# A change to a kernel

A Trainium2 kernel in raw Bass. Each change is traced through the code before it is run; then its result is given, and at the end why.

## The inputs

From the reference program:

~~~python
kernel_name = 'mk_macaron_d1_jaxref_r8_187b8b'
~~~

The reference program's inputs, by name, type and shape:

~~~text
L0_attn_x: float32 [4, 1024, 128]
L0_attn_Wq: float32 [128, 128]
L0_attn_Wk: float32 [128, 128]
L0_attn_Wv: float32 [128, 128]
L0_attn_Wo: float32 [128, 128]
L0_ffn_wqkv: float32 [2, 128, 1536]
L0_ffn_q_scale: float32 [2, 64]
L0_ffn_k_scale: float32 [2, 64]
L0_ffn_wo: float32 [2, 512, 128]
L0_ffn_ln_g: float32 [2, 128]
L0_ffn_ln_b: float32 [2, 128]
L0_ffn_w1: float32 [2, 128, 682]
L0_ffn_b1: float32 [2, 682]
L0_ffn_w2: float32 [2, 341, 128]
L0_ffn_b2: float32 [2, 128]
~~~

## The kernel

This version passes the check below. Parts that the changes do not touch are left out, as marked.

~~~python
from contextlib import ExitStack
import numpy as np
import concourse.bass as bass
from concourse import mybir
F32 = mybir.dt.float32
BF16 = mybir.dt.bfloat16
I32 = mybir.dt.int32
ALU = mybir.AluOpType
ACT = mybir.ActivationFunctionType
AX = mybir.AxisListType.X
P = 128
B, S = 4, 1024
NT = S // P
TOK = B * S
FH, FD = 8, 64
INNER = FH * FD
PAIRS = FH // 2
WIN = 64
UNITS = 2 * PAIRS
DEPTH = 2
HID = 341
CH = 3
CHN = [min(P, HID - P * j) for j in range(CH)]
GH, GD = 16, 8
STACK = 96
LN_EPS = 1e-5
ROOT_BITS = 0x5f3759df
BLOCKS = 8
CW = TOK // BLOCKS
HEADS = B * GH
TURN = 4
CHUNKS = [(i, c) for i in range(NT) for c in range(1 + i // 4)]
VW = GD + 1
class Count:
    def __init__(self, sem, per, by=1, first=1):
        self.sem, self.per, self.by, self.first = sem, per, by, first
    def at(self, layer, n, c):
        return (layer * NT + n) * (self.per * self.by) + (self.first + c * self.by)
def need(eng, count, layer, n, c):
    v = count.at(layer, n, c)
    if not isinstance(v, int) or v > count.first:
        eng.wait_ge(count.sem, v)
def program(nc, x, wqkv, qkscale, wo, w1, w2, cols, rope_cos, rope_sin, bandmask, identb_d, identf_d,
            gw, g_cos, g_sin, causal, stack_tail, out):
    ctx = ExitStack()
    with ctx:
        def sb(name, shape, dt=F32):
            return ctx.enter_context(nc.sbuf_tensor(name, shape, dt))
        def sem(name):
            return ctx.enter_context(nc.semaphore(name))
# ... lines 51 to 93 left out
        ps = [ctx.enter_context(nc.psum_tensor(f"ps{i}", [P, 2, 512], F32)) for i in range(2)]
        psr = ctx.enter_context(nc.psum_tensor("psr", [P, 4, 512], F32))
# ... lines 96 to 101 left out
        parts = [t[:].rearrange("p a u k -> p (a u k)").bitcast(BF16)[:, 0:6 * CW].rearrange("p (a j t) -> p a j t", a=2, j=3)
                 for t in (pr, prT)]
        kst, qst = [t[:].rearrange("p a u k -> p (a u k)").bitcast(BF16).rearrange("p (u t) -> p u t", u=TURN)
                    for t in (pr, prT)]
        v_all = y_att[:].rearrange("p b t -> p (b t)")[:, 4:4 + TOK]
        o_all = y_mid[:].rearrange("p b t -> p (b t)")[:, 4:4 + TOK]
        pT = [t1[:, 0, :], t1[:, 1, 0:896], t2[:, 0, 0:768], t2[:, 1, 0:640],
              qkn[:, 0, 0:512], qkn[:, 0, 512:896], qkn[:, 1, 0:256], qkn[:, 1, 256:384]]
        acc = psr[:, 2:4, :]
        acc_sb = sqk
        causal_s = sb("causal_s", [P, 2, P], BF16)
        vh = sb("vh", [P, 2, NT, VW])
# ... lines 114 to 119 left out
        scratch = nc.dram_tensor("scratch", (2, HEADS, 3, GD, S), BF16, kind="Internal").ap()
# ... lines 121 to 186 left out
        N_MEMSET = 12
# ... lines 188 to 198 left out
        gparts_out = [sem(f"gparts_out{u}") for u in range(2)]
        st_in = [sem(f"st_in{u}") for u in range(TURN)]
        tail_in = sem("tail_in")
        p1_ps = one("p1_ps", len(CHUNKS))
# ... lines 203 to 209 left out
        nT_sb = one("nT_sb", 1)
        nT_in = [sem(f"nT_in{u}") for u in range(TURN)]
        p2_ps = one("p2_ps", NT)
        p2_exp = one("p2_exp", NT)
        vh_done = one("vh_done", 1)
        pv_ps = one("pv_ps", 2)
        acc_done = one("acc_done", 1)
        fin_ps = one("fin_ps", 1)
        osum_done = one("osum_done", 1)
        orec_done = one("orec_done", 1)
# ... lines 220 to 226 left out
        credits = {
# ... lines 228 to 230 left out
            "scalar": [sq_done, qkt_sb, pt_sb, o2_sb, v_sb, exp_done, hq_done, lnv_done, rstd_done,
                       gelu_done, p2_exp, acc_done],
            "tensor": [qk_ps, v_ps, qkt_ps, pt_ps, o2_ps, s_ps, wo_ps, mean_ps, var_ps, g_ps, a_ps, w2_ps,
                       p1_ps, nT_ps, p2_ps, pv_ps, fin_ps],
            "gpsimd": [t2_done, p_norm],
        }
        def steps(eng, step, layer0):
            for lay in range(layer0, layer0 + DEPTH):
                for n in range(2):
                    step((layer0, lay, n))
                with eng.Fori(2, NT - 1) as n:
                    step((layer0, lay, n))
                step((layer0, lay, NT - 1))
            for n in range(2):
                step((layer0, layer0 + DEPTH, n))
        def back(cur, d):
            layer0, lay, n = cur
            if not isinstance(n, int):
                return lay, n - d
            t = (lay - layer0) * NT + n - d
            return (layer0 + t // NT, t % NT) if 0 <= t < DEPTH * NT else None
        def item(cur, s, lag):
            return (back(cur, 0), s - lag) if s >= lag else (back(cur, 1), s - lag + B)
        def head_steps(eng, step):
            for i in range(TURN):
                step(i, i)
            with eng.Fori(1, HEADS // TURN) as g:
                for u in range(TURN):
                    step(g * TURN + u, u)
            for u in range(3):
                step(HEADS + u, u)
        def live(i, back):
            return not isinstance(i, int) or back <= i < HEADS + back
        def ring1(i, u):
            jobs = [("max", i, c) for c in range(len(CHUNKS))] if live(i, 0) else []
            if live(i, 1):
                jobs.insert(8, ("nT", i - 1, 0))
            first = (u + 1) % 2 if not isinstance(i, int) or i else 0
            return [(*job, (first + n) % 2) for n, job in enumerate(jobs)]
        def ring1_free(eng, i, jobs, n):
            if n < 2:
                kind, head, c = "max", i - 1, len(CHUNKS) - 2 + n
                if isinstance(head, int) and head < 0:
                    return
            else:
                kind, head, c, _ = jobs[n - 2]
            need(eng, p1_max if kind == "max" else nT_sb, 0, head, c + 1)
        def ring2(i, u):
            jobs = [("exp", i - 2, kt) for kt in range(NT)] if live(i, 2) else []
            if live(i, 3):
                jobs.insert(4, ("fin", i - 3, 0))
            first = (u + 1) % 2 if not isinstance(i, int) or i > 2 else 0
            return [(*job, (first + n) % 2) for n, job in enumerate(jobs)]
        def ring2_free(eng, i, jobs, n):
            if n < 2:
                kind, head, c = "exp", i - 3, NT - 2 + n
                if isinstance(head, int) and head < 0:
                    return
            else:
                kind, head, c, _ = jobs[n - 2]
            need(eng, p2_exp if kind == "exp" else osum_done, 0, head, c + 1)
        RING = [(s, kind, i) for s in range(B) for kind, i in (("qkt", 0), ("qkt", 1), ("pt", 0), ("pt", 1), ("o2", 0), ("o2", 1))]
        RING_LAG = {"qkt": 1, "pt": 2, "o2": 2}
        RING_FREE = {"qkt": qkt_sb, "pt": pt_sb, "o2": o2_sb}
        def bank_of(s, kind, i):
            return RING.index((s, kind, i)) % 3
        def ring_free(eng, cur, s, kind, i):
            at = RING.index((s, kind, i))
            for places in range(3, 3 * len(RING), 3):
                gone, j = divmod(len(RING) - 1 - at + places, len(RING))
                slot, kind_j, i_j = RING[len(RING) - 1 - j]
                lag = RING_LAG[kind_j]
                tile = back(cur, gone + (slot < lag))
                if tile is not None:
                    need(eng, RING_FREE[kind_j], *tile, 2 * ((slot - lag) % B) + i_j + 1)
                    return
        SHARED = [("v", 0, 0, v_sb), ("g", 0, 2, gelu_done), ("g", 1, 2, gelu_done), ("g", 2, 2, gelu_done),
# ... lines 308 to 311 left out
        def shared_free(eng, cur, name, number=0):
            at = [job[:2] for job in SHARED].index((name, number))
            for places in range(1, 3 * len(SHARED)):
                gone, j = divmod(len(SHARED) - 1 - at + places, len(SHARED))
                _, number_j, d, frees = SHARED[len(SHARED) - 1 - j]
                tile = back(cur, gone + d)
                if tile is not None:
                    need(eng, frees, *tile, number_j + 1)
                    return
        block = ctx.enter_context(nc.Block())
        def turn_at(i, u, per, first):
            if isinstance(i, int):
                return (i // TURN) * per + first
            return (i - u) * (per // TURN) + first
        @block.sync
        def _(sp):
# ... lines 328 to 337 left out
            def load_attention(lay):
                l = lay % DEPTH
                if lay == DEPTH:
                    sp.wait_ge(w_ps, NT)
                need(sp, v_ps, lay, 0, 0)
                need(sp, qk_ps, lay, 0, 0)
                sp.dma_start(wqkv_s[:], wqkv[l]).then_inc(wqkv_in, 16)
                need(sp, tab_scaled, lay, 0, 0)
                sp.dma_start(scl[:], qkscale[l]).then_inc(scl_in, 16)
            def load_wo(lay):
                need(sp, wo_ps, lay, 0, 0)
                sp.dma_start(wo_s[:], wo[lay % DEPTH].rearrange("(j p) n -> p j n", p=P)).then_inc(wo_in, 16)
            def load_mlp(lay):
                l = lay % DEPTH
                need(sp, a_ps, lay, 0, 0)
                sp.dma_start(w1_s[:], w1[l]).then_inc(w1_in, 16)
                need(sp, w2_ps, lay, 0, 0)
                sp.dma_start(w2_s[:, 0:2, :], w2[l, 0:2 * P, :].rearrange("(j p) n -> p j n", p=P)).then_inc(w2_in, 16)
                sp.dma_start(w2_s[0:CHN[2], 2, :], w2[l, 2 * P:HID, :]).then_inc(w2_in, 16)
                need(sp, yo_done, lay, 0, 0)
                sp.dma_start(cols_s[:], cols[l]).then_inc(w2_in, 16)
            def step(cur):
                layer0, lay, n = cur
                if lay > layer0 and lay < layer0 + DEPTH and isinstance(n, int) and n == 0:
                    load_attention(lay)
                for s in range(B):
                    if back(cur, 0) is not None:
                        tile = back(cur, 0)
                        need(sp, v_sb, *tile, s + 1)
                        sp.dma_start(vprev[WIN:P, s, :], vown[0:WIN, s, :]).then_inc(v_hi[s].sem, 16)
                    tile, b = item(cur, s, 2)
                    if tile is not None:
                        need(sp, o2_ps, *tile, 2 * b + 2)
                        sp.dma_start(vprev[0:WIN, b, :], vown[WIN:P, b, :]).then_inc(v_lo[b].sem, 16)
                if lay > layer0 and lay < layer0 + DEPTH and isinstance(n, int) and n < 2:
                    (load_wo, load_mlp)[n](lay)
            sp.wait_ge(memsets, N_MEMSET)
# ... lines 375 to 394 left out
            for u in range(2):
                sp.wait_ge(gparts_out[u], 96 * (B + 1))
            for u in range(TURN):
                sp.dma_start(kst[3 * 3 * GD:STACK, u, :], stack_tail[0]).then_inc(tail_in, 16)
            def load_stacks(i, u):
                need(sp, pv_ps, 0, i - TURN + 1, 0) if live(i, TURN) else None
                src = scratch[0, bass.ds(i, 1), :, :, :].rearrange("o j d t -> (o j d) t").unsqueeze(0)
                sp.dma_start(qst[0:9 * GD, u, :], src.broadcast_to([3, 3 * GD, S])).then_inc(st_in[u], 16)
                sp.dma_start(qst[9 * GD:STACK, u, :], stack_tail[1]).then_inc(st_in[u], 16)
                for j in range(3):
                    sp.dma_start(kst[3 * GD * j:3 * GD * (j + 1), u, :],
                                 scratch[1, bass.ds(i, 1), j, :, :].broadcast_to([3, GD, S])).then_inc(st_in[u], 16)
            def store_max(i, u):
                need(sp, nT_sb, 0, i, 1)
                sp.dma_start(qst[9 * GD:9 * GD + 3, u, :], nT[:, u % 2, :]).then_inc(nT_in[u], 16)
            def head_step(i, u):
                if live(i, 0):
                    load_stacks(i, u)
                if live(i, 2):
                    store_max(i - 2, (u - 2) % TURN)
            for i in range(TURN):
                head_step(i, i)
            with sp.Fori(1, HEADS // TURN) as g:
                for u in range(TURN):
                    head_step(g * TURN + u, u)
            for i in range(HEADS, HEADS + 2):
                head_step(i, i % TURN)
            load_attention(DEPTH)
            load_wo(DEPTH)
# ... lines 424 to 432 left out
        def _(pe):
# ... lines 434 to 444 left out
            def norm(k, src):
                base = 1 + k * BLOCKS
                with pe.Fori(0, BLOCKS // 2) as i:
                    for u in range(2):
                        pe.wait_ge(n_cen, base + 2 * i)
                        pe.matmul(ps_qk[:, u, :], ones[:], src[:, bass.ds((2 * i + u) * CW, CW)],
                                  start=True, stop=True).then_inc(n_mean, 1)
                    for u in range(2):
                        pe.wait_ge(n_sq, k * BLOCKS + 2 * i + u + 1)
                        pe.matmul(ps_s[:, u, :], ones[:], t1[:, u, 0:CW], start=True, stop=True).then_inc(n_var, 1)
            xf = xT[:, :, :].rearrange("p b t -> p (b t)")
            def step(cur):
                tile0, tile1, tile2 = (back(cur, d) for d in range(3))
                def project_v(s):
                    shared_free(pe, cur, "v", s)
                    pe.matmul(psm[:], hs[:, s, :], wqkv_s[:, 2 * INNER:], start=True, stop=True).then_inc(v_ps.sem, 1)
                def project_qk(s):
                    if s == 0:
                        if isinstance(tile0[1], int) and tile0[1] == 0:
                            pe.wait_ge(wqkv_in, 16 * (tile0[0] + 1))
                        need(pe, hs_ready, *tile0, 2)
                    need(pe, qkn_done, *tile0, s)
                    for j in range(2):
                        last = pe.matmul(ps_qk[:, j, :], hs[:, s, :], wqkv_s[:, j * INNER:(j + 1) * INNER],
                                         start=True, stop=True)
                    last.then_inc(qk_ps.sem, 1)
                def turn_qk(s):
                    tile, b = item(cur, s, 1)
                    if tile is None:
                        return
                    need(pe, rot_done, *tile, b + 1)
                    for j in range(2):
                        ring_free(pe, cur, s, "qkt", j)
                        for i in range(PAIRS):
                            last = pe.transpose(psr[:, bank_of(s, "qkt", j), i * P:(i + 1) * P],
                                                t1[:, b % 2, j * INNER + i * P:j * INNER + (i + 1) * P], identf[:])
                        last.then_inc(qkt_ps.sem, 1)
                def scores(s):
# ... lines 483 to 490 left out
                    for j in range(PAIRS):
                        for w in range(2):
                            last = pe.matmul(ps_s[:, j // 2, ((j % 2) * 2 + w) * P:((j % 2) * 2 + w + 1) * P],
                                             qbd[:, b % 2, j, w, :], kT[:, b, j, w * WIN:w * WIN + P],
                                             start=False, stop=(j % 2 == 1 and w == 1), skip_group_check=True)
                    last.then_inc(s_ps.sem, 1)
                def turn_probs(s):
# ... lines 498 to 522 left out
                def gate(j):
                    if tile2 is None:
                        return
                    if j == 0:
                        pe.wait_ge(w1_in, 16 * (tile2[0] + 1))
                        need(pe, hn_done, *tile2, 2)
                    shared_free(pe, cur, "g", j)
                    pe.matmul(psm[0:CHN[j], :], w1_s[:, HID + j * P:HID + j * P + CHN[j]], hn[:],
                              start=True, stop=True).then_inc(g_ps.sem, 1)
                def linear(j):
                    if tile2 is None:
                        return
                    shared_free(pe, cur, "a", j)
                    pe.matmul(psm[0:CHN[j], :], w1_s[:, j * P:j * P + CHN[j]], hn[:],
                              start=True, stop=True).then_inc(a_ps.sem, 1)
                def out_mlp():
                    if tile2 is None:
                        return
                    pe.wait_ge(w2_in, 48 * (tile2[0] + 1))
                    shared_free(pe, cur, "w2")
                    for j in range(CH):
                        last = pe.matmul(psm[:], w2_s[0:CHN[j], j, :], act_t[0:CHN[j], j, :], start=(j == 0), stop=(j == CH - 1))
                    last.then_inc(w2_ps.sem, 1)
                def out_attention():
                    if tile1 is None:
                        return
                    pe.wait_ge(wo_in, 16 * (tile1[0] + 1))
                    need(pe, o2_sb, *tile1, 2 * B)
                    shared_free(pe, cur, "wo")
                    for j in range(PAIRS):
                        last = pe.matmul(psm[:], wo_s[:, j, :], oT[:, j, :, :], start=(j == 0), stop=(j == PAIRS - 1))
                    last.then_inc(wo_ps.sem, 1)
                def mean():
                    if tile1 is None:
                        return
                    need(pe, h1_done, *tile1, 2)
                    shared_free(pe, cur, "mean")
                    pe.matmul(psm[:], ones[:], h1[:], start=True, stop=True).then_inc(mean_ps.sem, 1)
                def variance():
                    if tile1 is None:
                        return
                    need(pe, hq_done, *tile1, 1)
                    shared_free(pe, cur, "var")
                    pe.matmul(psm[:], ones[:], hq[:], start=True, stop=True).then_inc(var_ps.sem, 1)
                for s in range(B):
                    if tile0 is not None:
                        project_qk(s)
                        project_v(s)
                    turn_qk(s)
                    if s == 0:
                        gate(0)
                    if s == 1:
                        linear(0)
                    if s == 2:
                        out_attention()
                    turn_probs(s)
                    if s == 0:
                        gate(1)
                    if s == 1:
                        linear(1)
                    if s == 3:
                        variance()
                    scores(s)
                    if s == 0:
                        gate(2)
                    if s == 1:
                        linear(2)
                    weigh_values(s)
                    if s == 1:
                        out_mlp()
                    if s == 2:
                        mean()
            pe.wait_ge(xt_sb, NT + 2)
            norm(0, xf)
            steps(pe, step, 0)
            need(pe, yo_done, DEPTH, 0, 0)
            norm(1, xf)
            pe.wait_ge(gw_in, 48)
            with pe.Fori(0, B) as b:
                for u in range(2):
                    pe.wait_ge(gz_done, 2 * b + u + 1)
                    pe.wait_ge(grot, 2 * (2 * b + u) + 1)
                    for j in range(2):
                        pe.matmul(ps_qk[:, j, :], gw_s[:, j, :], zs[u], start=True, stop=True)
                    for j in range(2):
                        last = pe.matmul(ps_s[:, j, :], gw_s[:, 2 + j, :], zs[u], start=True, stop=True)
                    last.then_inc(gqk_ps, 1)
                    pe.wait_ge(gv_sb, 2 * b + u + 1)
                    for i in range(4):
                        last = pe.matmul(psr[:, u, i * P:(i + 1) * P], zs[u][:, i * P:(i + 1) * P], gw_s[:, 4, :],
                                         start=True, stop=True)
                    last.then_inc(gv_ps, 1)
            pe.wait_ge(tail_in, 16 * TURN)
            pe.wait_ge(gv_sb, 2 * B + 2)
            pe.wait_ge(grot, 4 * B + 1)
            def max_job(i, u, c, bank):
                t, half = CHUNKS[c]
                lo, hi = half * 512, min((t + 1) * P, (half + 1) * 512)
                diag = hi == (t + 1) * P
                last = pe.matmul(psr[:, bank, 0:hi - lo], qst[0:STACK, u, t * P:(t + 1) * P], kst[0:STACK, u, lo:hi],
                                 start=True, stop=not diag)
                if diag:
                    last = pe.matmul(psr[:, bank, hi - lo - P:hi - lo], identb[:], causal_s[:, 0, :], start=False, stop=True)
                last.then_inc(p1_ps.sem, 1)
            def exp_job(i, u, kt, bank):
                if kt == 0:
                    pe.wait_ge(nT_in[u], turn_at(i, u, 16, 16))
                where = (ps_qk, ps_s)[bank]
                n = S - kt * P
                for lo in range(0, n, 512):
                    hi = min(n, lo + 512)
                    last = pe.matmul(where[:, lo // 512, 0:hi - lo], kst[0:STACK, u, kt * P:(kt + 1) * P],
                                     qst[0:STACK, u, kt * P + lo:kt * P + hi], start=True, stop=lo > 0)
                    if lo == 0:
                        last = pe.matmul(where[:, 0, 0:P], identb[:], causal_s[:, 1, :], start=False, stop=True)
                last.then_inc(p2_ps.sem, 1)
            def products(i, u, part, half):
                if part == 0 and half == 0:
                    need(pe, vh_done, 0, i, 1)
                    pe.wait_ge(zero_done, 1)
                    need(pe, acc_done, 0, i, 0)
                need(pe, p2_exp, 0, i, 4 * part + 4)
                for kt in range(4 * part, 4 * part + 4):
                    lo = max(kt * P, half * 512)
                    c = kt % 4
                    last = pe.matmul(acc[32 * c:32 * c + VW, half, lo - half * 512:512], vh[:, u % 2, kt, :],
                                     pT[kt][:, lo - kt * P:(half + 1) * 512 - kt * P],
                                     start=(part == 0), stop=(part == 1 or half == 0), skip_group_check=True)
                if half == 1:
                    last.then_inc(pv_ps.sem, 1)
            ORDER = "m0 e0 m1 e1 m2 m3 e2 m4 e3 m5 p00 m6 e4 m7 p01 e5 m8 e6 m9 e7 m10 e8 m11 m12 p11".split()
            def head_step(i, u):
                jobs1, jobs2 = ring1(i, u), ring2(i, u)
                if live(i, 0):
                    pe.wait_ge(st_in[u], turn_at(i, u, 80, 80))
                for kind_n in ORDER:
                    n = int(kind_n[1:])
                    if kind_n[0] == "m" and n < len(jobs1):
                        kind, head, c, bank = jobs1[n]
                        ring1_free(pe, i, jobs1, n)
                        if kind == "max":
                            max_job(head, u, c, bank)
                        else:
                            need(pe, n3_done, 0, head, 1)
                            pe.transpose(psr[0:3 * NT, bank, 0:P // 2].bitcast(BF16),
                                         nparts[:, (u - 1) % 2, :, :].rearrange("p j t -> p (j t)"),
                                         identb[:]).then_inc(nT_ps.sem, 1)
                    if kind_n[0] == "e" and n < len(jobs2):
                        kind, head, c, bank = jobs2[n]
                        ring2_free(pe, i, jobs2, n)
                        if kind == "fin":
                            need(pe, acc_done, 0, head, 1)
                            where = (ps_qk, ps_s)[bank]
                            for t in range(NT):
                                last = pe.transpose(where[:, t // 4, (t % 4) * P:(t % 4 + 1) * P],
                                                    acc_sb[:, t * P:(t + 1) * P], identf[:])
                            last.then_inc(fin_ps.sem, 1)
                        else:
                            exp_job(head, (u - 2) % TURN, c, bank)
                    if kind_n[0] == "p" and live(i, 2):
                        products(i - 2, (u - 2) % TURN, n // 10, n % 10)
            head_steps(pe, head_step)
            with pe.Fori(0, NT // 2) as i:
                for u in range(2):
                    pe.wait_ge(w_stage, 2 * i + u + 1)
                    pe.wait_ge(w_tsb, 2 * i + u + 1)
                    for b in range(B):
                        last = pe.transpose(ps_qk[:, u, b * P:(b + 1) * P], t1[:, u, b * P:(b + 1) * P], identf[:])
                    last.then_inc(w_tps, 1)
                    pe.wait_ge(w_tsb, 2 * i + u + 3)
                    pe.wait_ge(w_done, 2 * i + u + 1)
                    pe.matmul(ps_s[:, u, :], gw_s[:, 5, :], t2[:, u, 0:CW], start=True, stop=True).then_inc(w_ps, 1)
            pe.wait_ge(w_done, NT + 2)
            norm(2, xf)
            steps(pe, step, DEPTH)
            with pe.Fori(0, NT // 2) as i:
                for u in range(2):
                    pe.wait_ge(o_stage, 2 * i + u + 1)
                    pe.wait_ge(o_sb, 2 * i + u + 1)
                    for b in range(B):
                        last = pe.transpose(ps_qk[:, u, b * P:(b + 1) * P], prT[:, u, b, :], identf[:])
                    last.then_inc(o_ps, 1)
        @block.vector
        def _(dve):
            for c in credits["vector"]:
                dve.sem_inc(c.sem, 1)
            dve.sem_inc(n_cen, 1)
            dve.sem_inc(n_out, 1)
            for buf in (qbd[:], kT[:], vown[:], vprev[:]):
                dve.memset(buf, 0.0).then_inc(memsets, 1)
            dve.memset(ones[:], 1.0 / P).then_inc(memsets, 1)
            dve.memset(eps[:], LN_EPS).then_inc(memsets, 1)
            for y in (y_in, y_att, y_mid):
                dve.memset(y[:, :, 0:1], 0.0).then_inc(memsets, 1)
            dve.memset(w2_s[:, 2, :], 0.0).then_inc(memsets, 1)
            dve.memset(hs[:], 0.0).then_inc(memsets, 1)
            dve.memset(vh[:, :, :, GD:VW], 1.0).then_inc(memsets, 1)
            dve.wait_ge(memsets, N_MEMSET)
            dve.wait_ge(const_in, 96)
            def norm(k, src, dst, dst_off, dst_row):
                base = 1 + k * BLOCKS
                with dve.Fori(0, BLOCKS // 2) as i:
                    for u in range(2):
                        dve.wait_ge(n_mean, k * BLOCKS + 2 * i + u + 1)
                        dve.wait_ge(n_out, base + 2 * i)
                        dve.tensor_tensor(qkn[:, u, 0:CW], src[:, bass.ds((2 * i + u) * CW, CW)], ps_qk[:, u, :],
                                          ALU.subtract).then_inc(n_cen, 1)
                    for u in range(2):
                        dve.wait_ge(n_rstd, k * BLOCKS + 2 * i + u + 1)
                        dve.wait_ge(n_cen, base + 2 * i + u + 1)
                        dve.tensor_tensor(dst[:, bass.ds(i, 1), 1 + u * CW:1 + (u + 1) * CW].rearrange("p a t -> p (a t)"),
                                          qkn[:, u, 0:CW], t2[:, u, 0:CW], ALU.mult).then_inc(n_out, 1)
            def stage(lay, n):
                y = (y_in, y_mid)[lay % DEPTH]
                dve.wait_ge(v_ps.sem, v_ps.at(lay, n, 0))
                need(dve, qk_ps, lay, n, 0)
                if isinstance(n, int):
                    if lay % DEPTH:
                        need(dve, yo_done, lay - 1, n, 2)
                    else:
                        dve.wait_ge(n_out, 1 + BLOCKS * (2 * (lay // DEPTH) + 1))
                dve.tensor_copy(hs[0:64, :, :], y[0:64, :, bass.ds(n * P + 1, P)]).then_inc(hs_ready.sem, 1)
                dve.tensor_copy(hs[64:P, :, :], y[64:P, :, bass.ds(n * P, P)]).then_inc(hs_ready.sem, 1)
            def scale_tables(lay, n):
                dve.wait_ge(scl_in, 16 * (lay + 1))
                need(dve, t1_done, lay, n, 0)
                need(dve, t2_done, lay, n, 0)
                for i, tab in enumerate((ropec, ropes)):
                    dve.tensor_tensor(rope_n[:, i, :, :], tab[:, bass.ds(n, 1), :, :].rearrange("p o a d -> p (o a) d"),
                                      scl[:, i, :, :], ALU.mult).then_inc(tab_scaled.sem, 1)
            def step(cur):
                ahead, tile0, tile1, tile2 = (back(cur, d) for d in range(-1, 3))
                def sum_reciprocals(s):
                    tile, b = item(cur, s, 2)
                    if tile is None:
                        return
                    need(dve, exp_done, *tile, b + 1)
                    need(dve, p_norm, *tile, b - 1)
                    dve.reciprocal(psum_e[:, b % 2, 1, :], psum_e[:, b % 2, 0, :]).then_inc(rsum_done.sem, 1)
                def carry_keys(s):
                    tile, b = item(cur, s, 1)
                    if tile is None:
                        return
                    need(dve, s_ps, *tile, b - 3)
                    need(dve, qkt_sb, *tile, 2 * (b - B) + 2)
                    dve.tensor_copy(kT[:, b, :, 0:WIN], kT[:, b, :, P:P + WIN]).then_inc(k_carry.sem, 1)
                def squares(s):
                    need(dve, sq_done, *tile0, s + 1)
                    dve.tensor_reduce(ss[:], sqk[:].rearrange("p (h d) -> p h d", d=FD), axis=AX,
                                      op=ALU.add).then_inc(ss_red.sem, 1)
                    need(dve, ss_red, *tile0, s + 1)
                    dve.tensor_scalar(ssc[:], ss[:], 1e-24, None, ALU.max).then_inc(ss_clamp.sem, 1)
                    need(dve, ss_clamp, *tile0, s + 1)
                    dve.tensor_scalar(rn[:, 0, :].bitcast(I32), ssc[:].bitcast(I32), -0.5, float(ROOT_BITS), ALU.mult,
                                      ALU.add).then_inc(rn_guess.sem, 1)
                def newton(s, k):
                    if k == 0:
                        need(dve, rn_guess, *tile0, s + 1)
                    else:
                        need(dve, rn_step, *tile0, 9 * s + 3 * k)
                    dve.tensor_tensor(nw[:, 0, :], rn[:, k, :], rn[:, k, :], ALU.mult).then_inc(rn_step.sem, 1)
# ... lines 784 to 789 left out
                def normalise(s):
                    u = s % 2
                    need(dve, rn_step, *tile0, 9 * s + 9)
                    need(dve, t2_done, *tile0, 2 * s - 2)
                    need(dve, t1_done, *tile0, s - 1)
                    dve.tensor_tensor(qkn[:, u, :].rearrange("p (h d) -> p h d", d=FD),
                                      ps_qk[:].rearrange("p a (h d) -> p (a h) d", d=FD),
                                      rn[:, 3, :].unsqueeze(2).broadcast_to([P, 2 * FH, FD]),
                                      ALU.mult).then_inc(qkn_done.sem, 1)
                def rope_cosines(s):
                    u = s % 2
                    need(dve, qkn_done, *tile0, s + 1)
                    need(dve, tab_scaled, *tile0, 2)
                    need(dve, qkt_ps, *tile0, 2 * (s - 2) + 2)
                    dve.tensor_tensor(t1[:, u, :].rearrange("p (a h d) -> p a h d", a=2, d=FD),
                                      qkn[:, u, :].rearrange("p (a h d) -> p a h d", a=2, d=FD),
                                      rope_n[:, 0, :, :].unsqueeze(2).broadcast_to([P, 2, FH, FD]),
                                      ALU.mult).then_inc(t1_done.sem, 1)
                def rope_sum(s):
                    u = s % 2
                    need(dve, t2_done, *tile0, 2 * s + 2)
                    need(dve, t1_done, *tile0, s + 1)
                    dve.tensor_tensor(t1[:, u, :], t1[:, u, :], t2[:, u, :], ALU.add).then_inc(rot_done.sem, 1)
                def maxima(s):
                    tile, b = item(cur, s, 1)
                    if tile is None:
                        return
                    need(dve, s_ps, *tile, b + 1)
                    need(dve, exp_done, *tile, b - 1)
                    dve.tensor_reduce(nmax[:, b % 2, :], ps_s[:].rearrange("p a (u k) -> p (a u) k", k=P), axis=AX,
                                      op=ALU.max, negate=True).then_inc(max_done.sem, 1)
                def gated(j):
                    if tile2 is None:
                        return
                    need(dve, a_ps, *tile2, j + 1)
                    need(dve, gelu_done, *tile2, j + 1)
                    dve.scalar_tensor_tensor(out=act_t[0:CHN[j], j, :], in0=psm[0:CHN[j], :],
                                             scalar=cols_s[0:CHN[j], j:j + 1], in1=gel[0:CHN[j], j, :],
                                             op0=ALU.add, op1=ALU.mult).then_inc(glu_done.sem, 1)
# ... lines 829 to 858 left out
                def centre():
                    if tile1 is None:
                        return
                    need(dve, mean_ps, *tile1, 1)
                    need(dve, h1_done, *tile1, 2)
                    dve.tensor_tensor(hc[:], h1[:], psm[:], ALU.subtract).then_inc(hc_done.sem, 1)
                def layer_norm():
                    if tile1 is None:
                        return
                    need(dve, rstd_done, *tile1, 1)
                    need(dve, hc_done, *tile1, 1)
                    dve.tensor_tensor(hc[:], hc[:], rstd[:], ALU.mult).then_inc(hn_done.sem, 1)
                    need(dve, hn_done, *tile1, 1)
                    dve.wait_ge(w2_in, 48 * (tile1[0] + 1))
                    dve.tensor_scalar(hn[:], hc[:], cols_s[:, 6:7], cols_s[:, 7:8], ALU.mult,
                                      ALU.add).then_inc(hn_done.sem, 1)
                for s in range(B):
                    sum_reciprocals(s)
                    carry_keys(s)
                    if tile0 is not None:
                        squares(s)
                        newton(s, 0)
                    if s == 0 and tile0 is not None:
                        scale_tables(*tile0)
                    if s == 1:
                        gated(0)
                    if tile0 is not None:
                        newton(s, 1)
                        newton(s, 2)
# ... lines 888 to 890 left out
                    if s == 2:
                        attention_out()
                    if s == 3 and ahead is not None:
                        stage(*ahead)
                    maxima(s)
                    if s == 1:
                        gated(2)
                    if tile0 is not None:
                        rope_cosines(s)
                        rope_sum(s)
# ... lines 901 to 912 left out
            def stage_z(b, u):
                dve.wait_ge(n_out, 1 + 2 * BLOCKS)
                dve.tensor_copy(zs[u].unsqueeze(1), y_in[:, bass.ds(b, 1), 1 + u * CW:1 + (u + 1) * CW]).then_inc(gz_done, 1)
            dve.memset(acc, 0.0).then_inc(zero_done, 1)
            dve.wait_ge(gw_in, 48)
            with dve.Fori(0, B) as b:
# ... lines 919 to 941 left out
            def head_step(i, u):
                if live(i, 2):
                    need(dve, pv_ps, 0, i - 4, 2) if live(i, 4) else None
                    need(dve, vh_done, 0, i - 3, 1) if live(i, 3) else None
                    dve.tensor_scalar(vh[:, u % 2, :, 0:GD], v_all[:, bass.ds((i - 2) * (NT * GD), NT * GD)].rearrange("p (t d) -> p t d", d=GD),
                                      1.0, None, ALU.mult).then_inc(vh_done.sem, 1)
                jobs1 = ring1(i, u)
                if len(jobs1) < 6 and live(i, 1):
                    for k in range(5):
                        split_maxima(i - 1, (u - 1) % 2, k)
                for n, (kind, head, c, bank) in enumerate(jobs1):
                    if kind == "max":
                        t, half = CHUNKS[c]
                        cols_n = min((t + 1) * P, (half + 1) * 512) - half * 512
                        need(dve, p1_ps, 0, head, c + 1)
                        if c == 0 and live(i, 2):
                            need(dve, r1_done, 0, head - 2, 1)
                        dve.tensor_reduce(nm[:, u % 2, half, t:t + 1], psr[:, bank, 0:cols_n], axis=AX, op=ALU.max,
                                          negate=True).then_inc(p1_max.sem, 1)
                        if n < 5 and live(i, 1):
                            split_maxima(i - 1, (u - 1) % 2, n)
                    else:
                        need(dve, nT_ps, 0, head, 1)
                        if live(i, 3):
                            dve.wait_ge(nT_in[(u - 3) % TURN], turn_at(i - 3, (u - 3) % TURN, 16, 16))
                        dve.tensor_copy(nT[:, (u - 1) % 2, :], psr[0:3 * NT, bank, 0:P // 2].bitcast(BF16)).then_inc(nT_sb.sem, 1)
                    if n == 7 and live(i, 3):
                        finish(i - 3, (u - 3) % 2, fin_bank(i, u))
                if len(jobs1) < 6 and live(i, 3):
                    finish(i - 3, (u - 3) % 2, fin_bank(i, u))
            def fin_bank(i, u):
                return [bank for kind, _, _, bank in ring2(i, u) if kind == "fin"][0]
            def split_maxima(head, k, op):
                if op == 0:
                    need(dve, p1_max, 0, head, len(CHUNKS))
                    dve.tensor_tensor(nm[:, k, 0, 4:NT], nm[:, k, 0, 4:NT], nm[:, k, 1, 4:NT], ALU.min).then_inc(nm_done.sem, 1)
                elif op == 1:
                    need(dve, nm_done, 0, head, 1)
                    if live(head, 2):
                        need(dve, nT_ps, 0, head - 1, 0)
                    dve.tensor_copy(nparts[:, k, 0, :], nm[:, k, 0, :]).then_inc(n1_done.sem, 1)
                elif op == 2:
                    need(dve, n1_done, 0, head, 1)
                    dve.tensor_tensor(nres[:, k, :], nm[:, k, 0, :], nparts[:, k, 0, :], ALU.subtract).then_inc(r1_done.sem, 1)
                elif op == 3:
                    need(dve, r1_done, 0, head, 1)
                    dve.tensor_copy(nparts[:, k, 1, :], nres[:, k, :]).then_inc(n2_done.sem, 1)
                else:
                    need(dve, n2_done, 0, head, 1)
                    dve.tensor_tensor(nparts[:, k, 2, :], nres[:, k, :], nparts[:, k, 1, :], ALU.subtract).then_inc(n3_done.sem, 1)
            def finish(head, k, bank):
                where = (ps_qk, ps_s)[bank]
                need(dve, fin_ps, 0, head, 1)
                need(dve, o_done, 0, head, 0)
                dve.tensor_reduce(osum[:, k, :, :],
# ... lines 997 to 1028 left out
        def _(act):
# ... lines 1030 to 1034 left out
            with act.Fori(0, NT // 2) as i:
                for u in range(2):
                    act.wait_ge(xt_ps, 2 * i + u + 3)
                    act.activation(xT[:, :, bass.ds((2 * i + u) * P, P)], ps_qk[:, u, :].rearrange("p (b t) -> p b t", b=B),
                                   ACT.Copy).then_inc(xt_sb, 1)
            def norm(k):
                base = 1 + k * BLOCKS
# ... lines 1042 to 1051 left out
            def step(cur):
                tile0, tile1, tile2 = (back(cur, d) for d in range(3))
                def keep_values(s):
                    if tile0 is None:
                        return
                    need(act, v_ps, *tile0, s + 1)
                    need(act, v_lo[s], *tile0, 1)
                    act.activation(vown[:, s, :], psm[:], ACT.Copy).then_inc(v_sb.sem, 1)
                def keep_outputs(s):
                    tile, b = item(cur, s, 3)
# ... lines 1062 to 1064 left out
                    for h in range(2):
                        bank = psr[:, bank_of((b + 2) % B, "o2", h), :]
                        need(act, o2_ps, *tile, 2 * b + h + 1)
                        for i in range(2):
                            last = act.activation(
                                oT[i * 64:(i + 1) * 64, 2 * h:2 * h + 2, b, :].rearrange("p j (w q) -> p j w q", w=2),
                                bank[i * 64:(i + 1) * 64, :].rearrange("p (j w q) -> p j w q", j=2, w=2)[:, :, :, i * 64:(i + 1) * 64],
                                ACT.Copy)
                        last.then_inc(o2_sb.sem, 1)
                def squares(s):
                    if tile0 is None:
                        return
                    need(act, qk_ps, *tile0, s + 1)
                    need(act, ss_red, *tile0, s)
                    act.activation(sqk[:], ps_qk[:].rearrange("p a c -> p (a c)"), ACT.Square).then_inc(sq_done.sem, 1)
                def keep_qk(s):
                    tile, b = item(cur, s, 1)
                    if tile is None:
                        return
                    need(act, qkt_ps, *tile, 2 * b + 1)
                    need(act, s_ps, *tile, b - 1)
                    for h in range(2):
                        last = act.activation(
                            qbd[h * 64:(h + 1) * 64, b % 2, :, :, h * 64:(h + 1) * 64].rearrange("p j w q -> p (j w) q"),
                            psr[h * 64:(h + 1) * 64, bank_of(s, "qkt", 0), :].rearrange("p (j q) -> p j q", q=64), ACT.Copy)
                    last.then_inc(qkt_sb.sem, 1)
                    need(act, qkt_ps, *tile, 2 * b + 2)
                    need(act, k_carry, *tile, b + 1)
                    act.activation(kT[:, b, :, WIN:WIN + P], psr[:, bank_of(s, "qkt", 1), :].rearrange("p (j t) -> p j t", j=PAIRS),
                                   ACT.Copy).then_inc(qkt_sb.sem, 1)
                def keep_probs(s):
                    tile, b = item(cur, s, 2)
                    if tile is None:
                        return
                    need(act, o2_ps, *tile, 2 * (b - 2) + 2)
                    for h in range(2):
                        need(act, pt_ps, *tile, 2 * b + h + 1)
                        act.activation(prT[:, b % 2, 4 * h:4 * h + 4, :].rearrange("p u q -> p (u q)"),
                                       psr[:, bank_of(s, "pt", h), :], ACT.Copy).then_inc(pt_sb.sem, 1)
                def exponentials(s):
                    tile, b = item(cur, s, 1)
                    if tile is None:
                        return
                    u = b % 2
                    need(act, max_done, *tile, b + 1)
                    need(act, pt_ps, *tile, 2 * (b - 2) + 2)
                    need(act, rsum_done, *tile, b - 1)
                    for j in range(UNITS):
                        last = act.activation(pr[:, u, j, :], ps_s[:, j // 4, (j % 4) * P:(j % 4 + 1) * P], ACT.Exp,
                                              bias=nmax[:, u, j:j + 1], accum_out=psum_e[:, u, 0, j:j + 1])
                    last.then_inc(exp_done.sem, 1)
                def gelu(j):
                    if tile2 is None:
                        return
                    need(act, g_ps, *tile2, j + 1)
                    act.activation(gel[0:CHN[j], j, :], psm[0:CHN[j], :], ACT.Gelu,
                                   bias=cols_s[0:CHN[j], 3 + j:4 + j]).then_inc(gelu_done.sem, 1)
                def square_centred():
                    if tile1 is None:
                        return
                    need(act, hc_done, *tile1, 1)
                    act.activation(hq[:], hc[:], ACT.Square).then_inc(hq_done.sem, 1)
                def deviation():
                    if tile1 is None:
                        return
                    need(act, var_ps, *tile1, 1)
                    act.activation(hq[:], psm[:], ACT.Ln, bias=eps[:]).then_inc(lnv_done.sem, 1)
                    need(act, lnv_done, *tile1, 1)
                    act.activation(rstd[:], hq[:], ACT.Exp, scale=-0.5).then_inc(rstd_done.sem, 1)
                for s in range(B):
                    keep_outputs(s)
                    squares(s)
                    keep_values(s)
                    if s == 3:
                        square_centred()
                    if s == 0:
                        gelu(0)
                    keep_qk(s)
                    keep_probs(s)
                    if s == 0:
                        gelu(1)
                        gelu(2)
                    if s == 3:
                        deviation()
                    exponentials(s)
            norm(0)
            steps(act, step, 0)
            norm(1)
            with act.Fori(0, B) as b:
                for u in range(2):
                    v3 = lambda t: t[:, u, :].rearrange("p (a t) -> p a t", a=2)
                    act.wait_ge(gsum, 2 * b + u + 2)
                    act.activation(parts[u][:, :, 0, :], v3(t1), ACT.Copy).then_inc(gp1, 1)
                    act.wait_ge(gr1, 2 * b + u + 1)
                    act.activation(parts[u][:, :, 1, :], v3(t2), ACT.Copy).then_inc(gp2, 1)
            act.wait_ge(gp3, 2 * B)
            def head_step(i, u):
                for kind, head, c, bank in ring2(i, u):
                    if kind == "fin":
                        continue
                    n = S - c * P
                    need(act, p2_ps, 0, head, c + 1)
                    if live(head, 1):
                        need(act, pv_ps, 0, head - 1, 1 + c // 4)
                    act.activation(pT[c], (ps_qk, ps_s)[bank][:].rearrange("p a q -> p (a q)")[:, 0:n], ACT.Exp,
                                   scale=float(GD) ** -0.5).then_inc(p2_exp.sem, 1)
                if live(i, 2):
                    need(act, pv_ps, 0, i - 2, 2)
                    need(act, fin_ps, 0, i - 2, 0)
                    act.activation(acc_sb[:].rearrange("p (a q) -> p a q", a=2), acc, ACT.Copy).then_inc(acc_done.sem, 1)
            head_steps(act, head_step)
            with act.Fori(0, NT // 2) as i:
                for u in range(2):
                    act.wait_ge(w_tps, 2 * i + u + 3)
                    act.activation(t2[:, u, 0:CW], ps_qk[:, u, :], ACT.Copy).then_inc(w_tsb, 1)
            act.wait_ge(w_done, NT + 2)
            norm(2)
            steps(act, step, DEPTH)
            with act.Fori(0, NT // 2) as i:
                for u in range(2):
                    act.wait_ge(o_ps, 2 * i + u + 3)
                    act.wait_ge(o_out[u], 16 * i + 16)
                    act.activation(pr[:, u, 0:B, :].rearrange("p b t -> p (b t)"), ps_qk[:, u, :], ACT.Copy).then_inc(o_sb, 1)
        @block.gpsimd
        def _(pool):
            for c in credits["gpsimd"]:
                pool.sem_inc(c.sem, 1)
            pool.sem_inc(xt_ps, 2)
            pool.sem_inc(o_ps, 2)
            for c in (gv_ps, gv_sb, w_tps, w_tsb, w_done):
                pool.sem_inc(c, 2)
            for c in (grot, gsum):
                pool.sem_inc(c, 1)
            for u in range(2):
                pool.sem_inc(gparts_out[u], 96)
            for u in range(2):
                pool.sem_inc(o_out[u], 16)
            def step(cur):
                for s in range(B):
                    tile, b = item(cur, s, 2)
                    if tile is not None:
                        need(pool, rsum_done, *tile, b + 1)
                        pool.tensor_tensor(pr[:, b % 2, :, :], pr[:, b % 2, :, :],
                                           psum_e[:, b % 2, 1, :].unsqueeze(2).broadcast_to([P, UNITS, P]),
                                           ALU.mult).then_inc(p_norm.sem, 1)
                    tile = back(cur, 0)
                    if tile is not None:
                        u = s % 2
                        need(pool, qkn_done, *tile, s + 1)
                        need(pool, rot_done, *tile, s - 1)
                        need(pool, tab_scaled, *tile, 2)
                        for a in range(2):
                            src = qkn[:, u, :].rearrange("p (a h d) -> p a h d", a=2, d=FD)[:, :, :, (1 - a) * 32:(2 - a) * 32]
                            dst = t2[:, u, :].rearrange("p (a h d) -> p a h d", a=2, d=FD)[:, :, :, a * 32:(a + 1) * 32]
                            tab = rope_n[:, 1, :, a * 32:(a + 1) * 32].unsqueeze(2).broadcast_to([P, 2, FH, 32])
                            pool.tensor_tensor(dst, src, tab, ALU.mult).then_inc(t2_done.sem, 1)
            steps(pool, step, 0)
            steps(pool, step, DEPTH)
def rope_tables():
    half = np.arange(0, FD, 2, dtype=np.float32)
    inv = (1.0 / 10000.0 ** (half / FD)).astype(np.float32)
    t = np.arange(S, dtype=np.float32)
    freqs = (t[:, None] * inv[None, :]).astype(np.float32)
    base = ((half + 0.4 * FD) / (1.4 * FD)).astype(np.float32)
    power = ((t - S // 2) / float(WIN // 2)).astype(np.float32)
    scale = (base[None, :] ** power[:, None]).astype(np.float32)
    cos, sin = np.cos(freqs), np.sin(freqs)
    both = lambda a, b: np.stack([np.concatenate([a * scale * 8.0, b * scale * 8.0], 1),
                                  np.concatenate([a / scale, b / scale], 1)], 1)
    lay = lambda a: np.ascontiguousarray(a.astype(np.float32).reshape(NT, P, 2, FD).transpose(1, 0, 2, 3))
    return lay(both(cos, cos)), lay(both(-sin, sin))
def global_rope():
    half = GD // 2
    inv = (1.0 / 10000.0 ** (np.arange(half, dtype=np.float32) / half)).astype(np.float32)
    ang = (np.arange(S, dtype=np.float32)[:, None] * inv[None, :]).astype(np.float32)
    cos, sin = np.cos(ang).T, np.sin(ang).T
    tile = lambda a: np.ascontiguousarray(np.tile(a, (GH, 1)).astype(np.float32))
    return tile(np.concatenate([cos, cos])), tile(np.concatenate([-sin, sin]))
def band_mask():
    q = np.arange(P)[:, None, None] % WIN
    w = np.arange(2 * NT)[None, :, None]
    c = np.arange(P)[None, None, :]
    seen = (c >= q) & (c <= q + WIN) & ((w > 0) | (c >= WIN))
    return np.where(seen, 0.0, -1e30).astype(np.float32)
def kernel(L0_attn_x, L0_attn_Wq, L0_attn_Wk, L0_attn_Wv, L0_attn_Wo, L0_ffn_wqkv, L0_ffn_q_scale, L0_ffn_k_scale,
           L0_ffn_wo, L0_ffn_ln_g, L0_ffn_ln_b, L0_ffn_w1, L0_ffn_b1, L0_ffn_w2, L0_ffn_b2):
    import ml_dtypes
    import concourse.bacc as bacc
    from concourse.bass_utils import run_bass_kernel_spmd
    f = lambda a: np.ascontiguousarray(np.asarray(a))
    cols = np.zeros((DEPTH, P, 9), np.float32)
    for j in range(CH):
        cols[:, :CHN[j], j] = f(L0_ffn_b1)[:, j * P:j * P + CHN[j]]
        cols[:, :CHN[j], 3 + j] = f(L0_ffn_b1)[:, HID + j * P:HID + j * P + CHN[j]]
    cols[:, :, 6], cols[:, :, 7], cols[:, :, 8] = f(L0_ffn_ln_g), f(L0_ffn_ln_b), f(L0_ffn_b2)
    qk = np.stack([f(L0_ffn_q_scale), f(L0_ffn_k_scale)], 1)
    swapped = np.concatenate([qk[:, :, FD // 2:], qk[:, :, :FD // 2]], 2)
    qkscale = f(np.broadcast_to(np.stack([qk, swapped], 1)[:, None], (DEPTH, P, 2, 2, FD)))
    rope_cos, rope_sin = rope_tables()
    arrays = {
# ... lines 1265 to 1279 left out
    args = {k: nc.dram_tensor(k, a.shape, mybir.dt.from_np(a.dtype), kind="ExternalInput").ap() for k, a in arrays.items()}
    args["out"] = nc.dram_tensor("out", (B, S, P), F32, kind="ExternalOutput").ap()
# ... lines 1282 to 1285 left out
~~~

## The check

Each version is built for the chip and then run in the instruction-level simulator with its race detector on. The run must end, and the outputs must be finite and agree with the reference within bounds. A version can fail by a data race, a semaphore race, a deadlock, NaN or inf, wrong values, a read of memory that it has not written, or a refusal by the build. The simulator fills memory that was never written with NaN and refuses most reads of bytes that still belong to an earlier tile.

## Change 1, to the kernel above

~~~diff
--- before.py
+++ after.py
@@ -650,7 +650,7 @@
                                      start=(part == 0), stop=(part == 1 or half == 0), skip_group_check=True)
                 if half == 1:
                     last.then_inc(pv_ps.sem, 1)
-            ORDER = "m0 e0 m1 e1 m2 m3 e2 m4 e3 m5 p00 m6 e4 m7 p01 e5 m8 e6 m9 e7 m10 e8 m11 m12 p11".split()
+            ORDER = "m0 e0 m1 m2 e1 p11 m3 e2 m4 e3 m5 m6 e4 m7 p00 m8 e5 m9 p01 e6 m10 e7 m11 e8 m12".split()
             def head_step(i, u):
                 jobs1, jobs2 = ring1(i, u), ring2(i, u)
                 if live(i, 0):
@@ -679,8 +679,10 @@
                             last.then_inc(fin_ps.sem, 1)
                         else:
                             exp_job(head, (u - 2) % TURN, c, bank)
-                    if kind_n[0] == "p" and live(i, 2):
-                        products(i - 2, (u - 2) % TURN, n // 10, n % 10)
+                    if kind_n == "p11" and live(i, 3):
+                        products(i - 3, (u - 3) % TURN, 1, 1)
+                    elif kind_n[0] == "p" and n < 10 and live(i, 2):
+                        products(i - 2, (u - 2) % TURN, 0, n)
             head_steps(pe, head_step)
             with pe.Fori(0, NT // 2) as i:
                 for u in range(2):
@@ -1168,10 +1170,14 @@
                         need(act, pv_ps, 0, head - 1, 1 + c // 4)
                     act.activation(pT[c], (ps_qk, ps_s)[bank][:].rearrange("p a q -> p (a q)")[:, 0:n], ACT.Exp,
                                    scale=float(GD) ** -0.5).then_inc(p2_exp.sem, 1)
-                if live(i, 2):
-                    need(act, pv_ps, 0, i - 2, 2)
-                    need(act, fin_ps, 0, i - 2, 0)
-                    act.activation(acc_sb[:].rearrange("p (a q) -> p a q", a=2), acc, ACT.Copy).then_inc(acc_done.sem, 1)
+                    if c == 1 and live(i, 3):
+                        keep_products(i - 3)
+                if live(i, 3) and not live(i, 2):
+                    keep_products(i - 3)
+            def keep_products(head):
+                need(act, pv_ps, 0, head, 2)
+                need(act, fin_ps, 0, head, 0)
+                act.activation(acc_sb[:].rearrange("p (a q) -> p a q", a=2), acc, ACT.Copy).then_inc(acc_done.sem, 1)
             head_steps(act, head_step)
             with act.Fori(0, NT // 2) as i:
                 for u in range(2):
~~~

### Trace

**Step 1. The diff by hunk.**
- Hunk 1: `ORDER` is rewritten. `p11` moves from the end to after `e1`; `p00` and `p01` move later; some `m`/`e` places shift.
- Hunk 2: `p11` now runs `products(i - 3, (u - 3) % TURN, 1, 1)` under `live(i, 3)`. `p00`/`p01` stay on head i-2. Touched: `acc` (psr banks 2 and 3), `vh`, `pT`, `pv_ps`.
- Hunk 3: ScalarE's copy of `acc` into `acc_sb` moves from the end of the step (head i-2) to after `c == 1` (head i-3), or after the loop where `live(i, 3) and not live(i, 2)`. Touched: `acc_sb`, `acc_done`, waits on `pv_ps` and `fin_ps`.

**Step 2. Job lists.**
`CHUNKS` gives 4 tiles of one chunk and 4 of two, so 12 chunks. With the nT job, `jobs1` has 13 entries, m0..m12. `jobs2` in a steady step is exp 0..3, then fin (inserted at 4), then exp 4..7: e0..e8. The new `ORDER` names m0..m12, e0..e8, p00, p01 and p11 once each, so nothing is dropped.

**Step 3. Middle trip, i = 10: does TensorE's queue wait on its own later work?**
- e0, e1 are exps of head 8 (kt 0, 1). p11 is head 7, and waits `need(pe, p2_exp, 0, i, 4 * part + 4)`, all eight exps of head 7, issued in step 9. It closes.
- ScalarE: exps 0 and 1 of head 8 wait `pv_ps` at head 7, 1 + 0, given by p01 of step 9. Then `keep_products(7)` waits `pv_ps` at 2, given by p11 in step 10, which comes after e1. TensorE's next waits on ScalarE before p11 are for exps of the previous step: `ring2_free` with n < 2 asks for exp 6 and 7 of head 7. No cycle.
- e4 is fin of head 7: waits `need(pe, acc_done, 0, head, 1)`, posted after p11. p11 stands before e4 in `ORDER`. No cycle.
- p00 of head 8 waits `need(pe, acc_done, 0, i, 0)`, the copy of head 7. So `acc` is read before it is overwritten.

**Step 4. Buffers in a middle trip.**
- `pT[4..7]`: exps c >= 4 of head 8 wait `pv_ps` at head 7, 2, which is p11 of step 10. Reads precede rewrites.
- `pT[0..3]`: rewritten after p01 of head 7, whose part 0 is the last reader. p11 reads only kt 4..7.
- `vh`: p11 of head 7 at step 10 uses `(u - 3) % TURN % 2`, the odd slot. VectorE in step 10 fills the even slot for head 8, after `pv_ps` of head 6 at 2, which p11 of step 9 posts. In step 11 it fills the odd slot for head 9 after `pv_ps` of head 7 at 2. The slots are guarded.
- `acc_sb`: `need(act, fin_ps, 0, head, 0)` with head 7 asks that fin of head 6 be done, posted at e4 of step 9.

**Step 5. VectorE and the DMA queue.**
VectorE calls `finish(i - 3)` after n == 7. TensorE's fin, e4, stands before m7 in `ORDER`, so it does not need a later VectorE result than m5's ring slot. `load_stacks(i)` waits `pv_ps` at i-3, 0, so on p11 of head i-4 in step i-1. `store_max(i - 3)` is issued in head step i-1 before it, so e0 of step i-1 is not starved. No cycle there.

**Step 6. First trips.**
i = 2: `live(2, 3)` is false, so p11 and the copy are skipped; p00 and p01 of head 0 run. i = 3: p11 of head 0, then the copy, then fin of head 0 at e4. In the rolled loop `live` is true for a register index, covering i = 4..31. `keep_products` is defined after `head_step` but before `head_steps(act, head_step)` calls it, so the name resolves.

**Step 7. Last trips: does the drain keep p11 before fin?**
HEADS = 32; `for u in range(3)` runs i = 32, 33, 34.
- i = 32: `jobs1` is just nT of head 31; `jobs2` has nine entries with fin of head 29 at e4. p11 of head 29 precedes it.
- i = 33: `live(33, 1)` is 1 <= 33 < 33, false, so `jobs1` is empty. `live(33, 2)` holds: exps of head 31, fin of head 30 at e4, p11 of head 30 before it, then p00 and p01 of head 31.
- i = 34: `live(34, 2)` is 2 <= 34 < 34, false, so the exp list is empty. `live(34, 3)` is 3 <= 34 < 35, true. `jobs.insert(4, ("fin", i - 3, 0))` on an empty list puts fin of head 31 at index 0. It is therefore **e0**.

In `ORDER`, e0 is the second entry and p11 the sixth. So at i = 34 TensorE reaches `need(pe, acc_done, 0, head, 1)` for head 31 before it issues `products(31, 3, 1, 1)`.

**Step 8. Can that wait be met another way?**
`acc_done` is incremented in two printed places: the one credit ScalarE is listed for, and once per `keep_products`. Taking `one("acc_done", 1)` as `per` 1, by 1, first 1 (its body is left out), the target is 31 + 1 + 1 = 33: the credit plus 32 copies. Copies of heads 0..30 have run by the end of step 33, giving 32.

The 33rd is the copy of head 31. ScalarE's step 34 skips the only job (`continue` on fin) and calls `keep_products(31)` through `if live(i, 3) and not live(i, 2)`. That begins with `need(act, pv_ps, 0, head, 2)`. `pv_ps` gets two increments per head, from part 0 half 1 and part 1 half 1. For head 31 the first is p01 of step 33; the second is p11 of step 34, behind the blocked fin on TensorE's own stream.

A wait on TensorE's stream holds what follows it; the Trainium skill allows only weight loads to be pulled ahead of matmuls, with the matmuls in program order. The p11 matmuls cannot pass the wait.

In the code before the change, p11 of head 31 ran in step 33, so fin at e0 of step 34 had its copy coming. The move of p11 by one step broke this only in the drain.

**Step 9. Consequence.**
TensorE waits on `acc_done`, ScalarE waits on `pv_ps`, and VectorE's `finish(31)` waits on `fin_ps`. Nothing else increments those counts. The body of `finish` is partly left out, but the cycle does not need it.

**Step 10. Weighing.**
Slots, `pT`, `acc` and `acc_sb` are ordered in the steady trips. The cycle at i = 34 does not depend on timing: it occurs on every schedule, and no earlier fault was found. The forecast is a deadlock in the last head step, between fin of head 31 at e0 and p11 of head 31.

Verdict before the run: it deadlocks (chance of passing: 3 in 100).

### Result

The version deadlocked.

~~~text
DeadlockException: Deadlock detected!
simulate(): machine quiescent with 37 timeline(s) still parked — deadlock:
  core 0 I-13546: parked on SemWait { wait: SyncWait { sync_type: semaphore, id: 207, ant_name: Some("pv_ps"), wait_mode: sem_ge_imm, wait_value: Some(129), wait_reg: None }, receive_overhead_ns: 4 }
  core 0 I-15329: parked on SemWait { wait: SyncWait { sync_type: semaphore, id: 109, ant_name: Some("qkn_done"), wait_mode: sem_ge_imm, wait_value: Some(66), wait_reg: None }, receive_overhead_ns: 8 }
  core 0 I-4154: parked on SemWait { wait: SyncWait { sync_type: semaphore, id: 208, ant_name: Some("acc_done"), wait_mode: sem_ge_imm, wait_value: Some(65), wait_reg: None }, receive_overhead_ns: 29 }
  core 0 I-560: parked on SemWait { wait: SyncWait { sync_type: semaphore, id: 216, ant_name: Some("w_ps"), wait_mode: sem_ge_imm, wait_value: Some(8), wait_reg: None }, receive_overhead_ns: 0 }
  core 0 I-9432: parked on SemWait { wait: SyncWait { sync_t
~~~

## Trying a fix

Steps 7 to 9 found this cycle. With `HEADS` 64, the last step is 66: `acc_done` 65 is fin of head 63 at e0, and `pv_ps` 129 is its copy, awaiting p11 behind e0. The message is cut. That drain step must issue p11 first.

~~~diff
--- before.py
+++ after.py
@@ -656,5 +656,5 @@
                 if live(i, 0):
                     pe.wait_ge(st_in[u], turn_at(i, u, 80, 80))
-                for kind_n in ORDER:
+                for kind_n in ORDER if live(i, 0) or live(i, 2) else ("p11", "e0"):
                     n = int(kind_n[1:])
                     if kind_n[0] == "m" and n < len(jobs1):
~~~

Only i = 66 takes the short order: `jobs1` is empty and `jobs2` holds one fin, so p11 and e0 cover it. p11 waits only on exps of step 65, posts `pv_ps` 129, and the copy then posts `acc_done` 65. All other steps keep the new order. The remaining risk is a left-out consumer after the drain, or a race that the deadlock hid; the printed guards on `acc`, `pT` and `vh` look complete. Chance of passing: 90 in 100.

The patched version passed the check.

The run confirms that issuing p11 before fin at i = 66 removes the deadlock, and it shows no race behind it; the patched version was not run on a chip. The patch cures the fault and adds no wait. It gives up nothing of the change: every earlier step keeps the new `ORDER`, and step 66 has no exp job to overlap with p11. Moving p11 before e0 in `ORDER` itself would also reach this step, but would alter the middle trips.

## Why change 1 failed

The deciding rule comes from the code: a wait holds what follows it on its engine's stream, so a producer on that same stream must stand before a wait that needs its result. In the first kernel both p11 and the copy of head 63 belonged to step 65, one step before fin, so fin's place at the front of the last job list did no harm. The Trainium skill's hang guide names unsatisfiable semaphore waits as a hang cause, so a chip would hang too (not run).

The trace in hindsight. The forecast was right. Step 7 decided it, and step 8 closed the cycle.

Steps 6 to 10 carry a wrong constant or numbers that follow from it. Step 7 says "HEADS = 32", but `HEADS = B * GH` is 4·16 = 64. So step 6's "i = 4..31" is 4..63, and step 7's "i = 32, 33, 34" are 64, 65, 66. Step 7's `products(31, 3, 1, 1)` is `products(63, 3, 1, 1)`. Step 8's target "33" is 65, and its "giving 32" is 64, from the credit and the copies of heads 0..62. The other drain steps and heads in steps 7 and 8 are likewise 32 too low. Step 9's `finish(31)` is `finish(63)`, and step 10's "i = 34" and "head 31" are 66 and 63. The argument survives unchanged, and the patched version, which changes the order in that one drain step, passed.

Step 8 took `one("acc_done", 1)` from a left-out body; the printed 65 bears it out. Step 9's `fin_ps` wait is not in the printed part of the message. Step 5's "m5's ring slot" is imprecise: m6 also stands before e4, and it waits for VectorE's result of job 4. That result still comes before n == 7, so step 5's conclusion holds.

To carry over. When work moves one step later in a software-pipelined loop, run each drain step with its shortened job lists: a job inserted at a fixed index slides to the front, and its wait may then precede the moved producer on the same engine.
